# A change to a kernel

A Trainium2 kernel in raw Bass. Each change is traced through the code before it is run; then its result is given, and at the end why.

## The inputs

The reference program's inputs, by name, type and shape:

~~~text
x: float32 [8, 512, 512]
ctx_1024: float32 [8, 120, 512]
L0_xattn_Wk: float32 [512, 512]
L0_xattn_Wv: float32 [512, 512]
L0_xattn_bv: float32 [512]
L0_xattn_Wq: float32 [512, 512]
L0_xattn_bq: float32 [512]
L0_xattn_Wo: float32 [512, 512]
L0_xattn_bo: float32 [512]
L0_ffn_Wg: float32 [512, 8]
L0_ffn_bg: float32 [8]
L0_ffn_W1: float32 [8, 512, 512]
L0_ffn_b1: float32 [8, 512]
L0_ffn_W2: float32 [8, 512, 512]
L0_ffn_b2: float32 [8, 512]
~~~

## The kernel

This version passes the check below. Parts that the changes do not touch are left out, as marked.

~~~python
import concourse.bass as bass
from concourse import mybir
from contextlib import ExitStack
F32 = mybir.dt.float32
F16 = mybir.dt.float16
I32 = mybir.dt.int32
ALU = mybir.AluOpType
ACT = mybir.ActivationFunctionType
AX = mybir.AxisListType
P = 128
D = 512
C = D // P
B = 8
S = 512
# ... lines 15 to 20 stand in the diff
U = 8
G = 4
NTURN = NT // U
ROW = D + 4
SPAN = P + T
DUMMY = E * SPAN
NJ = (T + E * (P - 1)) // P
R = 3
NJTURN = NJ // R
OOB = T + 1
NW = 2 * C
WSCALE = 64.0
# ... lines 33 to 36 left out
def need(eng, sem, value):
    if not (isinstance(value, int) and value <= 0):
        eng.wait_ge(sem, value)
def wait_apart(eng, sem, value, waits):
    if isinstance(value, int):
        return need(eng, sem, value)
    eng.wait_ge(sem, value)
    eng.sem_inc(waits, 1)
class Count:
    def __init__(self, sem, base=0):
        self.sem, self.base, self.n = sem, base, 0
    def inc(self, ins):
        self.n += 1
        return ins.then_inc(self.sem, 1)
    @property
    def value(self):
        return self.base + self.n
def is_tile(t):
    return not isinstance(t, int) or 0 <= t < NT
def build(nc, x, ctx_in, Wk, Wv, bv, Wq, bq, Wo, bo, Wg, bg, W1, b1, W2, b2, out):
# ... lines 57 to 60 left out
    with ctx:
        def sb(name, shape, dt=F32):
            return ctx.enter_context(nc.sbuf_tensor(name, shape, dt))
        def sem(name):
            return ctx.enter_context(nc.semaphore(name))
        wall = sb("expert_weights", [P, (E * NW + GAP) * D])
        w_split = wall[:, :].bitcast(F16)
        w_of = wall[:, GAP * D:].rearrange("p (e m n) -> p e m n", e=E, m=2)
# ... lines 69 to 95 stand in the diff
        std1 = sb("std_x", [P, NT])
        negm1 = sb("neg_mean_x", [P, NT])
        nmr1 = sb("neg_mean_rstd_x", [P, NT])
# ... lines 99 to 106 stand in the diff
        zm = sb("gate_max", [P, G])
        pick = sb("expert_one_hot", [P, G, E], F16)
        picks = sb("group_picks", [P, E], F16)
        seen = sb("picks_seen", [P, 2, E], F16)
        slot_i = sb("slot_index", [P, U], I32)
        negj = sb("minus_tile_rows", [P, NJ])
# ... lines 113 to 115 left out
        jota = sb("tile_numbers", [P, NJ])
        eota = sb("expert_numbers", [P, E])
        table = sb("tile_table", [P, 3, NJ], I32)
        rows = work[:, 0:U * ROW].rearrange("p (u r) -> p u r", u=U)
# ... lines 120 to 123 left out
        probT = [work[0:K, rest + 3 * D + 2 * P + P * n:rest + 3 * D + 2 * P + P * (n + 1)] for n in range(2)]
# ... lines 125 to 127 left out
        bv_bc, bo_cb = (work[:, C * D + D * n:C * D + D * (n + 1)].rearrange("p (c t) -> p c t", c=C) for n in range(2))
# ... lines 129 to 134 left out
        wv_sb, wo_sb = (w_of[:, 5, m, :].rearrange("p (c n) -> p c n", c=C) for m in range(2))
# ... lines 136 to 151 left out
        bank = [ctx.enter_context(nc.psum_tensor(f"bank{n}", [P, D], F32)) for n in range(8)]
        ld = {n: sem(f"loaded_{n}") for n in ("ctx", "wv", "wo", "wg", "bias", "bo", "bg")}
# ... lines 154 to 162 left out
        consts = sem("constants_ready")
        pool_seq = sem("pool_sequence")
        dve_seq = sem("vector_sequence")
        pool_waits = sem("pool_waits_passed")
        dve_waits = sem("vector_waits_passed")
# ... lines 168 to 170 left out
        pre_dve = sem("preparation_copies_dve")
# ... lines 172 to 174 left out
        scal1 = sem("scales_of_x")
# ... lines 176 to 184 left out
        x1_done = sem("x1_done")
        stats2 = sem("stats_of_x1")
# ... lines 187 to 194 left out
        row_in = [sem(f"row_tile_loaded_{r}") for r in range(R)]
# ... lines 196 to 201 left out
        hb_done = sem("hidden_biased")
        g_done = sem("gelu_done")
        tg_done = sem("gelu_transposed")
        gh_done = sem("geluT_hi_copied")
        gl_done = sem("geluT_lo_done")
# ... lines 207 to 213 stand in the diff
            return len(jobs) - count
        J_KQ = job("both", C)
        J_BIAS = job("dve")
        J_GSUM = job("dve")
        J_CTX = job("both", B)
        J_WOT = job("act", C)
        J_OV = job("both", C)
        J_U = job("act")
        J_WOG = job("act")
        J_KEYS = [job("act") for _ in range(C)]
        J_WVG = job("act")
# ... lines 225 to 233 left out
        def copied(eng, n):
            if jobs[n] != "both":
                eng.wait_ge(pre_act if jobs[n] == "act" else pre_dve, copies(jobs[n], n))
            else:
                eng.wait_ge(pre_dve, copies("dve", n))
        block = ctx.enter_context(nc.Block())
        @block.sync
        def _(sp):
            def chunked(w):
                return w.rearrange("(c p) n -> p c n", p=P)
            def load_expert(e, loaded):
                for m, w in enumerate((W1, W2)):
                    sp.dma_start(wall[:, bass.ds((e * NW + m * C + GAP) * D, C * D)].rearrange("p (c n) -> p c n", c=C),
                                 w[bass.ds(e, 1)].rearrange("e (c p) n -> p (e c) n", p=P)).then_inc(loaded, 16)
# ... lines 248 to 256 left out
            sp.dma_start(ctx_nat[0:K, :, :], ctx_in.rearrange("b k d -> k b d")).then_inc(ld["ctx"], 16)
            load_group(1)
            sp.dma_start(wo_sb, chunked(Wo)).then_inc(ld["wo"], 16)
            load_group(2)
            sp.dma_start(wv_sb, chunked(Wv)).then_inc(ld["wv"], 16)
# ... lines 262 to 267 left out
            sp.wait_ge(stats1, NT)
            load_expert(NEARLY - 2, w_early[NEARLY - 2])
            sp.wait_ge(pre_mm, J_WVG + 1)
            load_expert(NEARLY - 1, w_early[NEARLY - 1])
            def load_x(t, u):
                need(sp, x1_done, 2 * t - 2 * U + 2)
                sp.dma_start(xs[:, u, :], x_rows[bass.ds(t * P, P), :]).then_inc(x_in[u], 16)
            for u in range(U):
                if u == C:
                    sp.wait_ge(pre_mm, NJOBS)
                    sp.wait_ge(pre_dve, copies("dve"))
# ... lines 279 to 283 left out
            for u in range(U):
                sp.wait_ge(x1_done, 2 * (NT - U + u) + 2)
                sp.dma_start(xs[:, u, :], chunked((W1, W2)[u // C][E - 1])[:, u % C, :]).then_inc(w_last[u], 16)
                if u == C:
                    sp.wait_ge(s_done, NT)
# ... lines 289 to 293 left out
            def load_rows(j, r):
                sp.wait_ge(res_ready, j + 1)
                start = sp.value_load(table[0:1, 0, bass.ds(j, 1)], min_val=0, max_val=DUMMY)
                sp.dma_start(rrow[r], routed[bass.ds(start, P), :]).then_inc(row_in[r], 16)
            for r in range(R):
                load_rows(r, r)
            sp.wait_ge(pv_done, NT)
# ... lines 301 to 305 left out
        def _(pool):
            seq = Count(pool_seq)
            def link(ins):
                seq.inc(ins)
                pool.wait_ge(pool_seq, seq.value)
            pool.sem_inc(res_ready, R)
            nc.gpsimd.memset(ones_f[:, :], 1.0).then_inc(consts, 1)
            nc.gpsimd.memset(ones_h[:, :], 1.0).then_inc(consts, 1)
            nc.gpsimd.memset(half[:, :], -0.5).then_inc(consts, 1)
            nc.gpsimd.memset(key_bias[:, :], 0.0).then_inc(consts, 1)
            nc.gpsimd.iota(seen[:, 0, :], pattern=[[SPAN // P, E]], base=1, channel_multiplier=0,
                           allow_small_or_imprecise_dtypes=True).then_inc(consts, 1)
            link(nc.gpsimd.memset(ident[:, :], 0.0))
            nc.gpsimd.affine_select(out=ident[:, :], in_=ident[:, :], compare_op=ALU.not_equal, fill=1.0, base=0,
                                    pattern=[[-1, P]], channel_multiplier=1).then_inc(consts, 1)
            link(nc.gpsimd.memset(before[:, :], 1.0))
            nc.gpsimd.affine_select(out=before[:, :], in_=before[:, :], compare_op=ALU.is_gt, fill=0.0, base=0,
                                    pattern=[[1, P]], channel_multiplier=-1).then_inc(consts, 1)
            nc.gpsimd.iota(base_row[:, :], pattern=[[SPAN, E]], base=P, channel_multiplier=0,
                           allow_small_or_imprecise_dtypes=True).then_inc(consts, 1)
            nc.gpsimd.iota(first_pick[:, :], pattern=[[-1, E]], base=E, channel_multiplier=0,
                           allow_small_or_imprecise_dtypes=True).then_inc(consts, 1)
            nc.gpsimd.iota(jota[:, :], pattern=[[1, NJ]], base=0, channel_multiplier=0,
                           allow_small_or_imprecise_dtypes=True).then_inc(consts, 1)
# ... lines 330 to 335 stand in the diff
            link(nc.gpsimd.memset(pad_row[:, D + 2:D + 3].bitcast(I32), OOB))
            ids = rows[:, :, D + 2].bitcast(I32)
            for e in range(E + 1):
                pool.dma_start(routed[SPAN * e:SPAN * e + P, :], pad_row).then_inc(pad_out, 16)
            pool.wait_ge(stats1, NT)
# ... lines 341 to 346 stand in the diff
            pool.wait_ge(pre_dve, copies("dve"))
            link(nc.gpsimd.iota(ids, pattern=[[P, U]], base=0, channel_multiplier=1))
# ... lines 349 to 365 stand in the diff
                for j in range(G * g, G * (g + 1)):
                    pool.indirect_dma_start(routed, bass.IndirectOffsetOnAxis(ap=slot_i[:, j:j + 1], axis=0),
                                            rows[:, j, :], None).then_inc(sent[j], 16)
            def renumber(c, i, g):
                gs = slice(G * g, G * (g + 1))
                for j in range(G * g, G * (g + 1)):
                    wait_apart(pool, sent[j], i * 16 + 16, pool_waits)
                c.inc(nc.gpsimd.tensor_scalar(ids[:, gs], ids[:, gs], float(P * U), 1.0, ALU.add, ALU.mult))
                wait_apart(pool, pool_seq, c.value, pool_waits)
# ... lines 375 to 384 left out
            per_turn = 2 * 5
# ... lines 386 to 390 left out
            def xhat(j, r, turn):
                wait_apart(pool, row_in[r], 16 * turn + 16, pool_waits)
                wait_apart(pool, tx2_done, j, pool_waits)
                nc.gpsimd.tensor_scalar(xn2, rrow[r][:, 0:D], rrow[r][:, D:D + 1], rrow[r][:, D + 1:D + 2],
                                        ALU.add, ALU.mult).then_inc(xn2_ready, 1)
            def residual(j, r, turn):
                wait_apart(pool, out_sent[r], 16 * turn, pool_waits)
                ex = pool.value_load(table[0:1, 2, bass.ds(j, 1)], min_val=0, max_val=(E - 1) * D)
                nc.gpsimd.tensor_copy(out_id[:, r:r + 1], rrow[r][:, D + 2:D + 3].bitcast(I32))
                nc.gpsimd.tensor_tensor(res[r], rrow[r][:, 0:D], vals[:, bass.ds(ex, D)],
                                        ALU.add).then_inc(res_ready, 1)
            def send(j, r):
                wait_apart(pool, out_done, j + 1, pool_waits)
# ... lines 404 to 424 left out
        def _(act):
            chunk_rows = "(c p) -> c p"
            act.dma_start(brow12[0:C, :], bq.rearrange(chunk_rows, p=P)).then_inc(ld["bias"], 16)
            act.dma_start(brow12[C:2 * C, :], bv.rearrange(chunk_rows, p=P)).then_inc(ld["bias"], 16)
            act.dma_start(brow12[2 * C:3 * C, :], bo.rearrange(chunk_rows, p=P)).then_inc(ld["bias"], 16)
# ... lines 430 to 432 left out
            def copy(n, dst, src, scale=1.0):
                assert jobs[n] in ("act", "both")
                act.wait_ge(pre_mm, n + 1)
                nc.scalar.activation(dst, src, ACT.Copy, scale=scale).then_inc(pre_act, 1)
            def high(n):
                need(act, low_done, n - GAP + 1)
                nc.scalar.activation(w_split[:, bass.ds(n * 2 * D, D)], wall[:, bass.ds((n + GAP) * D, D)],
                                     ACT.Copy, scale=WSCALE).then_inc(high_done, 1)
            for k in range(C):
                n = J_KQ + k
                copy(n, kq[:, 0, k, :], bank[n % 8][:, :], WSCALE)
            for b in range(B):
                n = J_CTX + b
                copy(n, ctxT[:, 0, :, K * b:K * (b + 1)], bank[n % 8][:, 0:C * K].rearrange("p (c s) -> p c s", c=C))
            for k in range(C):
                n = J_WOT + k
                copy(n, woT[:, k, :], bank[n % 8][:, :])
            for k in range(C):
                n = J_OV + k
# ... lines 452 to 470 stand in the diff
                n = J_KEYS[m]
                c, h = m // 2, m % 2
                dst = keys[:, :].rearrange("p (b c k) -> p b c k", b=B, c=C)[:, 4 * h:4 * h + 4, c, 0:K]
                copy(n, dst, bank[n % 8][:, 0:4 * K].rearrange("p (b k) -> p b k", b=4), SCALE / WSCALE)
                if m % C == 0:
                    act.wait_ge(w_early[2 + m // C], 32)
                for q in range(2):
                    high(2 * NW + 2 * m + q)
            act.wait_ge(consts, NCONST)
# ... lines 480 to 486 stand in the diff
                    high(n)
            def normalise(t, j, turn):
                act.wait_ge(x_in[j], turn * 16 + 16)
                need(act, tx_done, t)
                nc.scalar.activation(xn, xs[:, j, :], ACT.Identity, bias=nmr1[:, bass.ds(t, 1)],
                                     scale=rstd1[:, bass.ds(t, 1)]).then_inc(xn_ready, 1)
            def xT(t, j):
                act.wait_ge(tx_done, t + 1)
                need(act, s_done, t - 1)
                nc.scalar.activation(xnT[j % 2], bank[0][:, :].rearrange("p (c t) -> p c t", c=C),
                                     ACT.Copy).then_inc(xT_done, 1)
            def exp(t, j):
                act.wait_ge(s_read, 2 * t + 2)
                need(act, pt_done, t - 1)
                nc.scalar.activation(prob[j % 2], bank[2 + j % 2][:, 0:K], ACT.Exp, bias=negmax[:, j:j + 1],
                                     accum_out=rowsum[:, j:j + 1]).then_inc(exp_done, 1)
            def pT(t, j):
# ... lines 504 to 509 stand in the diff
                if is_tile(k + 1):
                    normalise(k + 1, (j + 1) % U, turn + (j + 1) // U)
                if is_tile(k - 1):
# ... lines 513 to 519 stand in the diff
            act.wait_ge(w_late, 32)
            with act.Fori(1, NTURN) as i:
                for j in range(U):
                    step(i * U + j - 1, (j - 1) % U, i + (j - 1) // U)
                    if j % G == G - 1:
                        high(NEARLY * NW + 2 * (i - 1) + j // G)
            for n in range(NEARLY * NW + 2 * (NTURN - 1), E * NW):
                k = NT - 1 + n - (NEARLY * NW + 2 * (NTURN - 1))
                if k < NT + 2:
                    step(k, k % U, k // U)
                if n >= (E - 1) * NW:
                    act.wait_ge(w_last[n % NW], 16)
                high(n)
            nc.scalar.activation(rinv[:, 0:1], half[:, 0:1], ACT.Gelu)
            for u in range(U):
                act.wait_ge(sent[u], 16 * NTURN)
            def x2T_high(j):
# ... lines 537 to 560 left out
        def _(dve):
            seq = Count(dve_seq)
            def link(ins):
                seq.inc(ins)
                dve.wait_ge(dve_seq, seq.value)
# ... lines 566 to 568 left out
            def low_part(n, a, src, scale=1.0):
                assert jobs[n] == "both"
                dve.wait_ge(pre_act, copies("act", n))
                nc.vector.scalar_tensor_tensor(a[1], src, scale, a[0], ALU.mult, ALU.subtract).then_inc(pre_dve, 1)
            def moments_of_x(n):
# ... lines 574 to 576 left out
                dve.wait_ge(dve_seq, seq.value)
                for u in range(M):
                    nc.vector.bn_aggr(mv1[:, M * n + u, :], stats[:, u, :]).then_inc(stats1, 1)
                dve.wait_ge(stats1, M * (n + 1))
            moments_of_x(0)
            for k in range(C):
                n = J_KQ + k
                low_part(n, [kq[:, h, k, :] for h in range(2)], bank[n % 8][:, :], WSCALE)
                if k == 1:
                    moments_of_x(1)
            n = J_BIAS
            ready(n)
            nc.vector.tensor_copy(bcol[:, :], bank[n % 8][:, 0:3 * C]).then_inc(pre_dve, 1)
            dve.wait_ge(pre_dve, copies("dve", J_BIAS))
# ... lines 591 to 597 stand in the diff
                low_part(n, [ctxT[:, h, :, K * b:K * (b + 1)] for h in range(2)],
                     bank[n % 8][:, 0:C * K].rearrange("p (c s) -> p c s", c=C))
            def low(n):
                dve.wait_ge(high_done, n + 1)
                nc.vector.scalar_tensor_tensor(w_split[:, bass.ds(n * 2 * D + D, D)], wall[:, bass.ds((n + GAP) * D, D)],
                                               WSCALE, w_split[:, bass.ds(n * 2 * D, D)], ALU.mult,
# ... lines 604 to 606 left out
            for n in range(2, NT // M):
                moments_of_x(n)
                if n == 5:
                    dve.wait_ge(pre_mm, J_CTX + B)
                    link(nc.vector.tensor_copy(bv_bc, bcol[:, C:2 * C].unsqueeze(2).to_broadcast([P, C, P])))
                    link(nc.vector.tensor_copy(bo_cb, bcol[:, 2 * C:3 * C].unsqueeze(2).to_broadcast([P, C, P])))
                    k = 0
                    low_part(J_OV + k, [ov[:, h, k, :] for h in range(2)], bank[(J_OV + k) % 8][:, :], WSCALE)
                if 6 <= n < 6 + C - 1:
                    k = n - 5
                    low_part(J_OV + k, [ov[:, h, k, :] for h in range(2)], bank[(J_OV + k) % 8][:, :], WSCALE)
                for m in range(at_group[n]):
                    low(n_low + m)
                    if n == NT // M - 1 and m == 1:
                        dve.wait_ge(rows_split, 1)
                        nc.vector.scalar_tensor_tensor(row_split[:, 1, :, :], row_weights[:, :, :], WSCALE,
                                                       row_split[:, 0, :, :], ALU.mult, ALU.subtract)\
                            .then_inc(rows_split, 1)
                n_low += at_group[n]
# ... lines 626 to 645 stand in the diff
                ready(n)
                nc.vector.scalar_tensor_tensor(vals[0:K, D * b:D * (b + 1)], bank[n % 8][0:K, :], 1.0 / WSCALE,
                                               val_bias[0:K, :], ALU.mult, ALU.add).then_inc(pre_dve, 1)
# ... lines 649 to 655 stand in the diff
                    dve.wait_ge(dve_seq, c.value)
                def over_e(a):
                    return a.unsqueeze(2).to_broadcast([P, G, E])
                def over_t(a):
                    return a.unsqueeze(1).to_broadcast([P, G, E])
                dve.wait_ge(scal2, n + 1)
                link(nc.vector.tensor_reduce(zm[:, :], zl[:, :, :], AX.X, ALU.max))
                link(nc.vector.tensor_tensor(zt[:, :, :], zl[:, :, :], over_e(zm[:, :]), ALU.is_equal))
                link(nc.vector.tensor_tensor(zt[:, :, :], zt[:, :, :], over_t(first_pick[:, :]), ALU.mult))
                link(nc.vector.tensor_reduce(zm[:, :], zt[:, :, :], AX.X, ALU.max))
                nc.vector.tensor_tensor(pick[:, :, :], over_t(first_pick[:, :]), over_e(zm[:, :]),
                                        ALU.is_equal).then_inc(picked, 1)
            def place(c, n, g):
                gs = slice(G * g, G * (g + 1))
                def link(ins):
                    c.inc(ins)
                    dve.wait_ge(dve_seq, c.value)
                dve.wait_ge(ranked, n + 1)
                link(nc.vector.tensor_tensor(zt[:, :, :], bank[1][:, 0:G * E].rearrange("p (t e) -> p t e", t=G),
                                             pick[:, :, :], ALU.mult))
                with nc.allow_low_precision(reason="row numbers and counts below 64 are exact"):
                    nc.vector.tensor_reduce(slot_i[:, gs], zt[:, :, :], AX.X, ALU.add).then_inc(slotted, 1)
                    link(nc.vector.tensor_reduce(picks[:, :], pick[:, :, :].rearrange("p t e -> p e t"), AX.X,
                                                 ALU.add))
# ... lines 680 to 716 stand in the diff
                if is_tile(k - 1):
                    read_scores(k - 1, (j - 1) % U)
                if is_tile(k - 3):
                    mixed(c, k - 3, (j - 3) % U, turn if j >= 3 else turn - 1)
                if j % G == G - 1 and is_tile(k - 7):
# ... lines 722 to 728 stand in the diff
                for j in range(U):
                    step(c, i * U + j, j, i)
                    if j % G == G - 1:
                        low(NEARLY * NW + 2 * (i - 1) + j // G)
                assert c.n == per_turn, c.n
            c = Count(dve_seq, start + (NTURN - 1) * per_turn)
            n_low = NEARLY * NW + 2 * (NTURN - 1)
            for k in range(NT, NT + U):
                step(c, k, k % U, k // U)
                for n in range((1, 1, 3, 1, 0, 0, 0, 0)[k - NT]):
                    low(n_low)
                    n_low += 1
            def link(ins):
                c.inc(ins)
                dve.wait_ge(dve_seq, c.value)
# ... lines 744 to 764 left out
            for n, width in ((1, NW * 2 * D), (2, D)):
                ins = nc.vector.tensor_scalar(table[:, n, :], tv[:, 0, :], float(E - 1), float(width), ALU.min, ALU.mult)
                if n == 1:
                    link(ins)
                else:
                    ins.then_inc(tabled, 1)
# ... lines 771 to 776 left out
            def bias(j):
                ex = dve.value_load(table[0:1, 2, bass.ds(j, 1)], min_val=0, max_val=(E - 1) * D)
                dve.wait_ge(h_done, j + 1)
                dve.wait_ge(g_done, j)
                nc.vector.scalar_tensor_tensor(hid, bank[1][:, :], 1.0 / WSCALE, keys[:, bass.ds(ex, D)], ALU.mult,
                                               ALU.add).then_inc(hb_done, 1)
# ... lines 783 to 790 left out
            def finish(j, r):
                dve.wait_ge(y_done, j + 1)
                dve.wait_ge(res_ready, j + 1 + R)
                nc.vector.scalar_tensor_tensor(res[r], bank[3][:, :], 1.0 / WSCALE, res[r], ALU.mult,
                                               ALU.add).then_inc(out_done, 1)
            def step(j, r):
                if not isinstance(j, int) or j + 1 < NJ:
                    bias(j + 1)
                if not isinstance(j, int) or j + 2 < NJ:
                    x2T_low(j + 2)
                finish(j, r)
                if not isinstance(j, int) or j + 1 < NJ:
                    gT_low(j + 1)
# ... lines 804 to 813 left out
        def _(pe):
            mm = nc.tensor.matmul
# ... lines 816 to 819 left out
            for e in range(C):
                pe.wait_ge(wkq_in[e], 32)
                for k in range(C):
                    last = mm(bank[(J_KQ + k) % 8][:, :], wk_sb[:, e, P * k:P * (k + 1)], wq_sb[:, e, :],
                              start=(e == 0), stop=(e == C - 1))
                    if e == C - 1:
                        last.then_inc(pre_mm, 1)
            pe.wait_ge(consts, NCONST)
            pe.wait_ge(ld["bias"], 48)
            n = J_BIAS
            nc.tensor.transpose(bank[n % 8][:, 0:3 * C], brow12[:, :], ident[0:3 * C, 0:3 * C]).then_inc(pre_mm, 1)
            pe.wait_ge(ld["wg"], 16)
            n = J_GSUM
            for e in range(C):
                last = mm(bank[n % 8][:, 0:E], ones_f[:, :], wg_sb[:, e, :], start=(e == 0), stop=(e == C - 1))
            last.then_inc(pre_mm, 1)
            pe.wait_ge(ld["ctx"], 16)
            for b in range(B):
                n = J_CTX + b
                free(n)
                for c in range(C):
                    last = nc.tensor.transpose(bank[n % 8][:, K * c:K * (c + 1)], ctx_nat[0:K, b, P * c:P * (c + 1)],
                                               ident[0:K, 0:K])
                last.then_inc(pre_mm, 1)
            pe.wait_ge(ld["wo"], 16)
            for k in range(C):
                n = J_WOT + k
                free(n)
                for c in range(C):
                    last = nc.tensor.transpose(bank[n % 8][:, P * c:P * (c + 1)], wo_sb[:, c, P * k:P * (k + 1)],
                                               ident[:, :])
                last.then_inc(pre_mm, 1)
            def small(n, i, w, cols, width):
                k, e = i // C, i % C
                return mm(bank[n % 8][:, width * k:width * (k + 1)], w[:, e, P * k:P * (k + 1)], cols[e],
                          start=(e == 0), stop=(e == C - 1))
# ... lines 856 to 860 left out
            free(J_U)
            free(J_WOG)
            bq_cols = [bcol[:, e:e + 1] for e in range(C)]
            wg_cols = [wg_mid[:, e, :] for e in range(C)]
            for k in range(C):
                n = J_OV + k
                free(n)
                for e in range(C):
# ... lines 869 to 875 stand in the diff
            for k in range(C):
                copied(pe, J_KQ + k)
            for b in range(B):
                copied(pe, J_CTX + b)
            copied(pe, J_WOG)
            free(J_WVG)
            wo_cols = [wo_gate[:, e, :] for e in range(C)]
            for c in range(C):
                for h in range(2):
                    n = J_KEYS[2 * c + h]
                    free(n)
                    for k in range(C):
                        for u, v in PARTS:
                            last = mm(bank[n % 8][:, 0:4 * K], kq[:, u, k, P * c:P * (c + 1)],
# ... lines 890 to 896 stand in the diff
            pe.wait_ge(rows_split, 2)
            for h in range(2):
                n = J_KB + h
# ... lines 900 to 906 stand in the diff
            n = J_VB
            free(n)
            pe.wait_ge(dve_seq, 6 * M + 2)
            for e in range(C):
                last = mm(bank[n % 8][:, :], bv_bc[:, e, :], woT[:, e, :], start=(e == 0), stop=(e == C - 1))
            last.then_inc(pre_mm, 1)
# ... lines 913 to 929 stand in the diff
            for b in range(B):
                n = J_VAL + b
                free(n)
                for k in range(C):
                    for u, v in PARTS:
                        last = mm(bank[n % 8][0:K, :], ctxT[:, u, k, K * b:K * (b + 1)], ov[:, v, k, :],
                                  start=(k == 0 and u + v == 0), stop=(k == C - 1 and u == 1))
                last.then_inc(pre_mm, 1)
            pe.wait_ge(pre_act, copies("act"))
            pe.wait_ge(pre_dve, copies("dve"))
            def transpose_x(t, j):
                pe.wait_ge(xn_ready, t + 1)
                need(pe, xT_done, t)
                for c in range(C):
                    last = nc.tensor.transpose(bank[0][:, P * c:P * (c + 1)], xn[:, P * c:P * (c + 1)], ident[:, :])
                last.then_inc(tx_done, 1)
            def scores(t, j, b):
                pe.wait_ge(xT_done, t + 1)
                for c in range(C):
                    mm(bank[2 + j % 2][:, 0:P], xnT[j % 2][:, c, :], keys[:, bass.ds((b * C + c) * P, P)],
                       start=(c == 0), stop=False)
                mm(bank[2 + j % 2][:, 0:P], ones_f[0:1, :], key_bias[0:1, bass.ds(b * P, P)],
                   start=False, stop=True).then_inc(s_done, 1)
            def transpose_p(t, j):
                pe.wait_ge(exp_done, t + 1)
                need(pe, x1_done, 2 * t - 3)
                nc.tensor.transpose(bank[4 + j % 2][0:K, 0:P], prob[j % 2], ident[:, :]).then_inc(pt_done, 1)
# ... lines 957 to 963 stand in the diff
                pe.wait_ge(picked, n + 1)
                o = bank[1][:, 0:G * E]
                mm(o, before[:, :], pick[:, :, :].rearrange("p t e -> p (t e)"), start=True, stop=False)
                for q in range(G - 1):
                    mm(bank[1][:, E * (q + 1):E * G], ones_h[:, :], pick[:, q:q + 1, :].to_broadcast([P, G - 1 - q, E]),
                       start=False, stop=False)
                mm(o, ones_h[:, :], seen[:, g:g + 1, :].to_broadcast([P, G, E]), start=False, stop=True)\
                    .then_inc(ranked, 1)
            def step(k, j, turn):
                if is_tile(k):
                    transpose_x(k, j)
                if is_tile(k - 1):
                    scores(k - 1, (j - 1) % U, 2 * turn + (j - 1) // G)
                if is_tile(k - 2):
                    transpose_p(k - 2, (j - 2) % U)
                if is_tile(k - 3):
                    mix(k - 3, (j - 3) % U, 2 * turn + (j - 3) // G)
                if j % G == 0 and is_tile(k - 8):
                    rank(2 * turn + (j - 8) // G, (j - 8) // G % 2)
# ... lines 983 to 990 left out
            mm(bank[1][:, 0:E], ones_h[:, :], seen[:, 0, :], start=True, stop=True).then_inc(counted, 1)
            pe.wait_ge(tabled, 1)
            pe.wait_ge(low_done, E * NW)
            def transpose_x2(j):
                pe.wait_ge(xn2_ready, j + 1)
                pe.wait_ge(x2l_done, j)
                for c in range(C):
                    last = nc.tensor.transpose(bank[0][:, P * c:P * (c + 1)], xn2[:, P * c:P * (c + 1)], ident[:, :])
                last.then_inc(tx2_done, 1)
            def product(o, a, first, low_ready, j):
# ... lines 1001 to 1005 left out
                for c in range(C):
                    last = mm(o, a[:, 1, c, :], w_split[:, bass.ds(first + 2 * c * D, D)], start=False, stop=(c == C - 1))
                return last
            def up(j, ex):
                pe.wait_ge(x2h_done, j + 1)
                pe.wait_ge(hb_done, j)
                product(bank[1][:, :], x2T, ex, x2l_done, j).then_inc(h_done, 1)
            def transpose_g(j):
                pe.wait_ge(g_done, j + 1)
                pe.wait_ge(gl_done, j)
                for c in range(C):
                    last = nc.tensor.transpose(bank[2][:, P * c:P * (c + 1)], gel[:, P * c:P * (c + 1)], ident[:, :])
                last.then_inc(tg_done, 1)
            def down(j, ex):
                pe.wait_ge(gh_done, j + 1)
                pe.wait_ge(out_done, j)
                product(bank[3][:, :], gelT, ex + C * 2 * D, gl_done, j).then_inc(y_done, 1)
            def experts(j, n):
                return nc.values_load_multi_w_load_instructions(
                    table[0:1, 1, bass.ds(j, n)], engines=[mybir.EngineType.PE], min_val=0,
                    max_val=(E - 1) * NW * 2 * D,
                    skip_runtime_bounds_check_because="the table is made from expert numbers held to E - 1")[1]
            transpose_x2(0)
            up(0, experts(0, 1)[0])
            transpose_x2(1)
            transpose_g(0)
            def step(j, ex, ex_before):
                up(j, ex)
# ... lines 1034 to 1044 stand in the diff
            down(NJ - 2, ex[1])
            transpose_g(NJ - 1)
            down(NJ - 1, ex[2])
_INS = ["x", "ctx_1024", "L0_xattn_Wk", "L0_xattn_Wv", "L0_xattn_bv", "L0_xattn_Wq", "L0_xattn_bq", "L0_xattn_Wo",
        "L0_xattn_bo", "L0_ffn_Wg", "L0_ffn_bg", "L0_ffn_W1", "L0_ffn_b1", "L0_ffn_W2", "L0_ffn_b2"]
# ... lines 1050 to 1063 left out
~~~

## The check

Each version is built for the chip and then run in the instruction-level simulator with its race detector on. The run must end, and the outputs must be finite and agree with the reference within bounds. A version can fail by a data race, a semaphore race, a deadlock, NaN or inf, wrong values, a read of memory that it has not written, or a refusal by the build. The simulator fills memory that was never written with NaN and refuses most reads of bytes that still belong to an earlier tile.

## Change 1, to the kernel above

~~~diff
--- before.py
+++ after.py
@@ -15,6 +15,7 @@
 K = 120
 E = 8
 T = B * S
+EM = E + 1
 EPS = 1e-5
 SCALE = float(D) ** -0.5
 NT = T // P
@@ -69,27 +70,28 @@
         keys = sb("keys_then_b1", [P, B * C * P])
         vals = sb("values_then_b2", [P, B * D])
         work = sb("work", [P, U * ROW + 4 * D])
-        key_bias = sb("key_bias_and_value_gates", [1 + E, B * P])
-        val_gate = sb("value_gate_columns", [K, B * E])
+        key_bias = sb("key_bias_and_value_gates", [1 + EM, B * P])
+        val_gate = sb("value_gate_columns", [K, B * EM])
         ident = sb("identity", [P, P])
         ones_f = sb("ones_f32", [P, P])
         ones_h = sb("ones_f16", [P, P], F16)
         before = sb("strictly_before", [P, P], F16)
         wg_sb = sb("gate_weights", [P, C, E])
         bg_bc = sb("gate_bias", [P, E])
-        wg_mid = sb("gate_weights_centred", [P, C, E])
-        vg_bias = sb("value_gate_bias", [P, E])
+        wg_mid = sb("gate_weights_centred", [P, C, EM])
+        vg_bias = sb("value_gate_bias", [P, EM])
         base_row = sb("expert_base_rows", [P, E])
         first_pick = sb("first_pick_rank", [P, E])
         half = sb("minus_half", [P, NT])
         brow12 = sb("bias_rows", [3 * C, P])
         bcol = sb("bias_columns", [P, 3 * C])
-        wo_gate = sb("wo_gate", [P, C, E])
-        row_weights = sb("row_weights", [P, C, 1 + E])
-        row_split = sb("row_weights_split", [P, 2, C, 1 + E], F16)
+        wo_gate = sb("wo_gate", [P, C, EM])
+        row_weights = sb("row_weights", [P, C, 1 + EM])
+        row_split = sb("row_weights_split", [P, 2, C, 1 + EM], F16)
         stats = sb("stats", [P, U, 6])
         mv1 = sb("mean_var_x", [P, NT, 2])
-        mv2 = sb("mean_var_x1", [P, U, 2])
+        sum_sq = sb("square_sums_x1", [P, U])
+        squares = sb("squares_unused", [P, D], mybir.dt.bfloat16)
         ve1 = sb("var_eps_x", [P, NT])
         ve2 = sb("var_eps_x1", [P, U])
         rstd1 = sb("rstd_x", [P, NT])
@@ -99,8 +101,8 @@
         negmax = sb("neg_row_max", [P, U])
         rowsum = sb("row_sums", [P, U])
         rinv = sb("row_sum_inverses", [P, U])
-        za = sb("gate_from_x", [P, U, E])
-        z = sb("gate_logits", [P, U, E])
+        za = sb("gate_and_mean_from_x", [P, NT * EM])
+        z = sb("gate_and_mean", [P, U, EM])
         zs = sb("gate_logits_scaled", [P, G, E])
         zl = sb("gate_logits_biased", [P, G, E])
         zt = sb("gate_scratch", [P, G, E])
@@ -207,7 +209,7 @@
         y_done = sem("expert_product_done")
         out_done = sem("output_tile_ready")
         out_sent = [sem(f"output_sent_{r}") for r in range(R)]
-        NCONST = 13
+        NCONST = 14
         jobs = []
         def job(eng, count=1):
             jobs.extend([eng] * count)
@@ -330,6 +332,7 @@
             nc.gpsimd.iota(negj[:, :], pattern=[[-P, NJ]], base=-P - DUMMY, channel_multiplier=0,
                            allow_small_or_imprecise_dtypes=True).then_inc(consts, 1)
             nc.gpsimd.memset(cum[:, :, :], 0.0).then_inc(consts, 1)
+            nc.gpsimd.memset(wg_mid[:, :, E], -1.0 / D).then_inc(consts, 1)
             nc.gpsimd.iota(eota[:, :], pattern=[[1, E]], base=0, channel_multiplier=0,
                            allow_small_or_imprecise_dtypes=True).then_inc(consts, 1)
             link(nc.gpsimd.memset(pad_row, 0.0))
@@ -341,6 +344,8 @@
             link(nc.gpsimd.tensor_scalar(ve1[:, :], mv1[:, :, 1], EPS, 1.0, ALU.add, ALU.mult))
             link(nc.gpsimd.tensor_tensor(rstd1[:, :], ve1[:, :], half[:, :], ALU.pow))
             link(nc.gpsimd.tensor_scalar(negm1[:, :], mv1[:, :, 0], -1.0, 0.0, ALU.mult, ALU.add))
+            nc.gpsimd.tensor_scalar(za[:, :].rearrange("p (t e) -> p t e", t=NT)[:, :, E], negm1[:, :], 1.0, 0.0, ALU.mult,
+                                    ALU.add).then_inc(scal1, 1)
             nc.gpsimd.tensor_tensor(nmr1[:, :], negm1[:, :], rstd1[:, :], ALU.mult).then_inc(scal1, 1)
             nc.gpsimd.tensor_tensor(std1[:, :], ve1[:, :], rstd1[:, :], ALU.mult).then_inc(scal1, 1)
             pool.wait_ge(pre_mm, NJOBS)
@@ -349,17 +354,17 @@
             link(nc.gpsimd.memset(rows[:, :, D + 3], 0.0))
             def scale(c, n, g):
                 gs = slice(G * g, G * (g + 1))
-                wait_apart(pool, stats2, n + 1, pool_waits)
-                c.inc(nc.gpsimd.tensor_scalar(ve2[:, gs], mv2[:, gs, 1], EPS, 1.0, ALU.add, ALU.mult))
+                wait_apart(pool, stats2, G * n + G, pool_waits)
+                c.inc(nc.gpsimd.tensor_scalar(ve2[:, gs], sum_sq[:, gs], 1.0 / D, EPS, ALU.mult, ALU.add))
                 wait_apart(pool, pool_seq, c.value, pool_waits)
                 c.inc(nc.gpsimd.tensor_tensor(rows[:, gs, D + 1], ve2[:, gs], half[:, 0:G], ALU.pow))
                 wait_apart(pool, pool_seq, c.value, pool_waits)
-                c.inc(nc.gpsimd.tensor_tensor(zs[:, :, :], z[:, gs, :],
+                c.inc(nc.gpsimd.tensor_scalar(rows[:, gs, D], z[:, gs, E], 1.0, 0.0, ALU.mult, ALU.add))
+                c.inc(nc.gpsimd.tensor_tensor(zs[:, :, :], z[:, gs, 0:E],
                                               rows[:, gs, D + 1].unsqueeze(2).to_broadcast([P, G, E]), ALU.mult))
                 wait_apart(pool, pool_seq, c.value, pool_waits)
                 nc.gpsimd.tensor_tensor(zl[:, :, :], zs[:, :, :], bg_bc[:, :].unsqueeze(1).to_broadcast([P, G, E]),
                                         ALU.add).then_inc(scal2, 1)
-                c.inc(nc.gpsimd.tensor_scalar(rows[:, gs, D], mv2[:, gs, 0], -1.0, 0.0, ALU.mult, ALU.add))
                 wait_apart(pool, pool_seq, c.value, pool_waits)
             def route(n, g):
                 wait_apart(pool, slotted, n + 1, pool_waits)
@@ -452,19 +457,20 @@
                 copy(n, ov[:, 0, k, :], bank[n % 8][:, :], WSCALE)
                 if k == 0:
                     act.wait_ge(w_early[0], 32)
+                if k == C - 1:
+                    n = J_U
+                    copy(n, row_weights[:, :, 0], bank[n % 8][:, 0:C], SCALE)
+                    n = J_WOG
+                    copy(n, wo_gate[:, :, :], bank[n % 8][:, 0:C * EM].rearrange("p (c e) -> p c e", c=C))
                 for m in range(2):
                     high(2 * k + m)
-            n = J_U
-            copy(n, row_weights[:, :, 0], bank[n % 8][:, 0:C], SCALE)
-            n = J_WOG
-            copy(n, wo_gate[:, :, :], bank[n % 8][:, 0:C * E].rearrange("p (c e) -> p c e", c=C))
             act.wait_ge(w_early[1], 32)
             for n in range(NW, 2 * NW):
                 high(n)
             for m in range(2 * C):
                 if m == C:
                     n = J_WVG
-                    copy(n, row_weights[:, :, 1:1 + E], bank[n % 8][:, 0:C * E].rearrange("p (c e) -> p c e", c=C))
+                    copy(n, row_weights[:, :, 1:1 + EM], bank[n % 8][:, 0:C * EM].rearrange("p (c e) -> p c e", c=C))
                     act.wait_ge(pre_act, copies("act", J_WVG))
                     nc.scalar.activation(row_split[:, 0, :, :], row_weights[:, :, :], ACT.Copy, scale=WSCALE)\
                         .then_inc(rows_split, 1)
@@ -480,7 +486,7 @@
             for h in range(2):
                 n = J_KB + h
                 copy(n, key_bias[:, :].rearrange("o (b k) -> o b k", b=B)[:, 4 * h:4 * h + 4, 0:K],
-                     bank[n % 8][0:1 + E, 0:4 * K].rearrange("p (b k) -> p b k", b=4), 1.0 / WSCALE)
+                     bank[n % 8][0:1 + EM, 0:4 * K].rearrange("p (b k) -> p b k", b=4), 1.0 / WSCALE)
             for e in range(NEARLY - 2, NEARLY):
                 act.wait_ge(w_early[e], 32)
                 for n in range(e * NW, (e + 1) * NW):
@@ -504,6 +510,11 @@
                 act.wait_ge(pt_done, t + 1)
                 need(act, pv_done, t - 1)
                 nc.scalar.activation(probT[j % 2], bank[4 + j % 2][0:K, 0:P], ACT.Copy).then_inc(pT_done, 1)
+            def spread(t, j):
+                act.wait_ge(x1_done, 2 * t + 2)
+                need(act, stats2, t)
+                nc.scalar.activation(squares[:, :], rows[:, j, 0:D], ACT.Square, bias=z[:, j, E:EM],
+                                     accum_out=sum_sq[:, j:j + 1]).then_inc(stats2, 1)
             def step(k, j, turn):
                 if is_tile(k):
                     xT(k, j)
@@ -513,7 +524,11 @@
                     exp(k - 1, (j - 1) % U)
                 if is_tile(k - 2):
                     pT(k - 2, (j - 2) % U)
-            act.wait_ge(scal1, 2)
+                if is_tile(k - 4) and (j - 4) % G < G - 1:
+                    spread(k - 4, (j - 4) % U)
+                if is_tile(k - 3) and (j - 3) % G == G - 1:
+                    spread(k - 3, (j - 3) % U)
+            act.wait_ge(scal1, 3)
             act.wait_ge(pre_mm, NJOBS)
             for k in range(-1, U - 1):
                 step(k, k % U, k // U)
@@ -591,7 +606,7 @@
             n = J_GSUM
             ready(n)
             dve.wait_ge(ld["wg"], 16)
-            nc.vector.scalar_tensor_tensor(wg_mid[:, :, :], bank[n % 8][:, 0:E].unsqueeze(1).to_broadcast([P, C, E]),
+            nc.vector.scalar_tensor_tensor(wg_mid[:, :, 0:E], bank[n % 8][:, 0:E].unsqueeze(1).to_broadcast([P, C, E]),
                                            -1.0 / D, wg_sb[:, :, :], ALU.mult, ALU.add).then_inc(pre_dve, 1)
             for b in range(B):
                 n = J_CTX + b
@@ -626,20 +641,20 @@
             assert n_low == (NEARLY - 2) * NW
             keys4 = keys[:, :].rearrange("p (b c k) -> p b c k", b=B, c=C)
             for c in range(C):
-                link(nc.vector.tensor_copy(keys4[:, :, c, K:P], wg_mid[:, c:c + 1, :].to_broadcast([P, B, E])))
+                link(nc.vector.tensor_copy(keys4[:, :, c, K:P], wg_mid[:, c:c + 1, 0:E].to_broadcast([P, B, E])))
             n = J_VB
             ready(n)
             dve.wait_ge(ld["bo"], 16)
             nc.vector.tensor_tensor(val_bias, bank[n % 8][:, :], bo_bc, ALU.add).then_inc(pre_dve, 1)
             n = J_VGB
             ready(n)
-            nc.vector.tensor_copy(vg_bias[:, :], bank[n % 8][:, 0:E]).then_inc(pre_dve, 1)
+            nc.vector.tensor_copy(vg_bias[:, :], bank[n % 8][:, 0:EM]).then_inc(pre_dve, 1)
             dve.wait_ge(pre_dve, copies("dve", J_VGB))
             n = J_VG
             ready(n)
             nc.vector.tensor_tensor(val_gate[:, :].rearrange("p (b e) -> p b e", b=B),
-                                    bank[n % 8][0:K, 0:B * (1 + E)].rearrange("p (b e) -> p b e", b=B)[:, :, 1:1 + E],
-                                    vg_bias[0:K, :].unsqueeze(1).to_broadcast([K, B, E]), ALU.add).then_inc(pre_dve, 1)
+                                    bank[n % 8][0:K, 0:B * (1 + EM)].rearrange("p (b e) -> p b e", b=B)[:, :, 1:1 + EM],
+                                    vg_bias[0:K, :].unsqueeze(1).to_broadcast([K, B, EM]), ALU.add).then_inc(pre_dve, 1)
             dve.wait_ge(pad_out, 16 * (E + 1))
             for b in range(B):
                 n = J_VAL + b
@@ -649,7 +664,7 @@
                 for m in range(2):
                     low((NEARLY - 2) * NW + 2 * b + m)
             dve.wait_ge(ld["bg"], 16)
-            dve.wait_ge(scal1, 2)
+            dve.wait_ge(scal1, 3)
             def pick_experts(c, n, g):
                 def link(ins):
                     c.inc(ins)
@@ -680,37 +695,20 @@
                 link(nc.vector.tensor_tensor(seen[:, 1 - g, :], seen[:, g, :], picks[:, :], ALU.add))
             def read_scores(t, j):
                 dve.wait_ge(s_done, t + 1)
-                nc.vector.tensor_scalar(za[:, j, :], bank[2 + j % 2][:, K:P], std1[:, bass.ds(t, 1)], None,
+                nc.vector.tensor_scalar(za[:, bass.ds(t * EM, E)], bank[2 + j % 2][:, K:P], std1[:, bass.ds(t, 1)], None,
                                         ALU.mult).then_inc(s_read, 1)
                 nc.vector.tensor_reduce(negmax[:, j:j + 1], bank[2 + j % 2][:, 0:K], AX.X, ALU.max,
                                         negate=True).then_inc(s_read, 1)
-            def moments(c, t, j):
-                dve.wait_ge(x1_done, 2 * t + 2)
-                c.inc(nc.vector.bn_stats(stats[:, j, :], rows[:, j, 0:D]))
-                return c.value
-            def mean_var(c, j, taken):
-                wait_apart(dve, dve_seq, taken, dve_waits)
-                ins = nc.vector.bn_aggr(mv2[:, j, :], stats[:, j, :])
-                if j % G == G - 1:
-                    ins.then_inc(stats2, 1)
-                else:
-                    c.inc(ins)
             def mixed(c, t, j, turn):
-                if j % G > 0:
-                    taken = moments(c, t - 1, j - 1)
                 dve.wait_ge(exp_done, t + 1)
                 c.inc(nc.vector.reciprocal(rinv[:, j:j + 1], rowsum[:, j:j + 1]))
                 dve.wait_ge(dve_seq, c.value)
                 dve.wait_ge(pv_done, t + 1)
-                nc.vector.scalar_tensor_tensor(z[:, j, :], bank[4 + j % 2][:, P:P + E], rinv[:, j:j + 1],
-                                               za[:, j, :], ALU.mult, ALU.add).then_inc(x1_done, 1)
+                nc.vector.scalar_tensor_tensor(z[:, j, :], bank[4 + j % 2][:, P:P + EM], rinv[:, j:j + 1],
+                                               za[:, bass.ds(t * EM, EM)], ALU.mult, ALU.add).then_inc(x1_done, 1)
                 need(dve, sent[j], 16 * turn)
                 nc.vector.scalar_tensor_tensor(rows[:, j, 0:D], bank[6 + j % 2][:, :], rinv[:, j:j + 1],
                                                xs[:, j, :], ALU.mult, ALU.add).then_inc(x1_done, 1)
-                if j % G > 0:
-                    mean_var(c, j - 1, taken)
-                if j % G == G - 1:
-                    mean_var(c, j, moments(c, t, j))
             def step(c, k, j, turn):
                 if j % G == 1 and is_tile(k - 9):
                     place(c, 2 * turn + (j - 9) // G, (j - 9) // G % 2)
@@ -722,7 +720,7 @@
                     pick_experts(c, 2 * turn + (j - 7) // G, (j - 7) // G % 2)
             for k in range(U):
                 step(seq, k, k, 0)
-            per_turn = U + 2 * U - 2 + 2 * (4 + 3)
+            per_turn = U + 2 * (4 + 3)
             start = seq.value
             with dve.Fori(1, NTURN) as i:
                 c = Count(dve_seq, start + i * per_turn - per_turn)
@@ -869,7 +867,7 @@
                     last = mm(bank[n % 8][:, :], wv_sb[:, e, P * k:P * (k + 1)], woT[:, e, :],
                               start=(e == 0), stop=(e == C - 1))
                     last_u = small(J_U, C * k + e, wk_sb, bq_cols, 1)
-                    last_wog = small(J_WOG, C * k + e, wo_sb, wg_cols, E)
+                    last_wog = small(J_WOG, C * k + e, wo_sb, wg_cols, EM)
                 last.then_inc(pre_mm, 1)
             last_u.then_inc(pre_mm, 1)
             last_wog.then_inc(pre_mm, 1)
@@ -890,7 +888,7 @@
                                       ctxT[:, v, k, 4 * K * h:4 * K * (h + 1)],
                                       start=(k == 0 and u + v == 0), stop=(k == C - 1 and u == 1))
                         if c < C // 2:
-                            last_wvg = small(J_WVG, C * (2 * c + h) + k, wv_sb, wo_cols, E)
+                            last_wvg = small(J_WVG, C * (2 * c + h) + k, wv_sb, wo_cols, EM)
                     last.then_inc(pre_mm, 1)
                     if 2 * c + h == C - 1:
                         last_wvg.then_inc(pre_mm, 1)
@@ -900,7 +898,7 @@
                 free(n)
                 for k in range(C):
                     for u, v in PARTS:
-                        last = mm(bank[n % 8][0:1 + E, 0:4 * K], row_split[:, u, k, :],
+                        last = mm(bank[n % 8][0:1 + EM, 0:4 * K], row_split[:, u, k, :],
                                   ctxT[:, v, k, 4 * K * h:4 * K * (h + 1)],
                                   start=(k == 0 and u + v == 0), stop=(k == C - 1 and u == 1))
                 last.then_inc(pre_mm, 1)
@@ -913,17 +911,17 @@
             n = J_VGB
             free(n)
             for e in range(C):
-                mm(bank[n % 8][:, 0:E], bv_bc[:, e, :], wo_gate[:, e, :], start=(e == 0), stop=False)
+                mm(bank[n % 8][:, 0:EM], bv_bc[:, e, :], wo_gate[:, e, :], start=(e == 0), stop=False)
             for e in range(C):
-                last = mm(bank[n % 8][:, 0:E], bo_cb[:, e, :], wg_mid[:, e, :], start=False, stop=(e == C - 1))
+                last = mm(bank[n % 8][:, 0:EM], bo_cb[:, e, :], wg_mid[:, e, :], start=False, stop=(e == C - 1))
             last.then_inc(pre_mm, 1)
             n = J_VG
             free(n)
             for h in range(2):
                 copied(pe, J_KB + h)
             for b in range(B):
-                last = nc.tensor.transpose(bank[n % 8][0:K, (1 + E) * b:(1 + E) * (b + 1)], key_bias[:, P * b:P * b + K],
-                                           ident[0:1 + E, 0:1 + E])
+                last = nc.tensor.transpose(bank[n % 8][0:K, (1 + EM) * b:(1 + EM) * (b + 1)], key_bias[:, P * b:P * b + K],
+                                           ident[0:1 + EM, 0:1 + EM])
             last.then_inc(pre_mm, 1)
             for k in range(C):
                 copied(pe, J_OV + k)
@@ -957,7 +955,7 @@
             def mix(t, j, b):
                 pe.wait_ge(pT_done, t + 1)
                 need(pe, x1_done, 2 * t - 2)
-                mm(bank[4 + j % 2][:, P:P + E], probT[j % 2], val_gate[:, bass.ds(b * E, E)], start=True, stop=True)
+                mm(bank[4 + j % 2][:, P:P + EM], probT[j % 2], val_gate[:, bass.ds(b * EM, EM)], start=True, stop=True)
                 mm(bank[6 + j % 2][:, :], probT[j % 2], vals[0:K, bass.ds(b * D, D)], start=True, stop=True)\
                     .then_inc(pv_done, 1)
             def rank(n, g):
@@ -1034,11 +1032,11 @@
                 transpose_x2(j + 1)
                 down(j - 1, ex_before)
                 transpose_g(j)
-            assert (NJ - 3) % R == 0
-            with pe.Fori(0, (NJ - 3) // R) as i:
-                ex = experts(i * R, R + 1)
-                for r in range(1, R + 1):
-                    step(i * R + r, ex[r], ex[r - 1])
+            assert (NJ - 3) % (2 * R) == 0
+            with pe.Fori(0, (NJ - 3) // (2 * R)) as i:
+                ex = experts(i * 2 * R, 2 * R + 1)
+                for r in range(1, 2 * R + 1):
+                    step(i * 2 * R + r, ex[r], ex[r - 1])
             ex = experts(NJ - 3, 3)
             step(NJ - 2, ex[1], ex[0])
             up(NJ - 1, ex[2])
~~~

### Trace

1. The diff, in order.
- `EM = 9`. `key_bias`, `wg_mid`, `vg_bias`, `wo_gate`, `row_weights` and `row_split` gain one column or row, and `val_gate` one column for each of the B batches. `mv2` goes; `sum_sq`, `squares` come. `za` becomes [P, 288], `z` [P, 8, 9].
- `NCONST` 14; a Pool memset of `wg_mid[:, :, E]`; a Pool write of the `za` mean columns, `scal1` now 3.
- Pool `scale`: waits on `stats2` at `G * n + G`, reads `sum_sq` and `z`.
- ACT: the J_U and J_WOG copies move up; `spread` is added, with two calls in `step`.
- DVE: `moments` and `mean_var` go; `mixed`, `read_scores` and `per_turn` change.
- PE: widths E to EM in banks; the final expert loop is unrolled by six.

2. Constants. The increments on `consts` are ones_f, ones_h, half, key_bias, seen, ident, before, base_row, first_pick, jota, negj, cum and eota, which is 13. The new memset makes 14, equal to `NCONST`. DVE writes `wg_mid[:, :, 0:E]`, bytes apart from column E. PE has waited `consts` at `NCONST` before any `small` product.

3. Widths. J_WOG uses 4 * 9 = 36 columns. J_VG uses 8 * 10 = 80 columns, with a 10-row input and `ident[0:10, 0:10]`. `mix` writes columns 128 to 136 of a 512-column bank. All stay in one bank. The ninth column carries -1/D through Wo, Wv, bv and bo, so it is minus the mean of the attention output. Adding `negm1` from `za` gives minus the mean of x1, which is the bias `spread` needs. `1.0 / D` times the square sum plus EPS is then variance plus EPS. The values agree.

4. `za`. Tile t uses columns 9t to 9t+8. DVE writes 9t to 9t+7, Pool wrote 9t+8 after a link on `negm1`, and DVE waits `scal1` at 3. Three increments exist: `za`, `nmr1`, `std1`. ACT waits for 3 as well. Ordered.

5. Moved copies. Does `act.wait_ge(pre_mm, J_U + 1)`, earlier by two `high` calls, form a cycle? PE increments for J_U after the J_OV loop and needs nothing from those `high` calls in the printed lines. The `pre_act` order stays OV, U, WOG. No cycle shows.

6. Counters. Pool `scale` has four `c.inc` before and after, plus one in `renumber`: five per group, matching `per_turn = 2 * 5`. DVE per turn has eight reciprocals, and per group four links in `pick_experts` and three in `place`: 8 + 2 * 7 = 22, equal to `U + 2 * (4 + 3)`. The assertion `c.n == per_turn` holds.

7. Reuse of `z`. Can DVE rewrite `z[:, j]` for tile t+8 while ACT or Pool still reads tile t's? For group n, DVE runs `pick_experts` at step 4n+7, waiting `scal2` at n+1. That follows Pool's reads, which follow all four `spread` increments. The first overwrite is at step 4n+11. Closed. `sum_sq[:, j]` is rewritten only after `x1_done` for t+8, itself after `sent[j]`, after Pool's read. `squares` is guarded by `need(act, stats2, t)`.

8. Schedule of `spread` by hand. At k = 4, 5, 6 the first call takes tiles 0, 1, 2, and at k = 6 the second call also takes tile 3. At k = 7 neither condition holds. At k = 8 tile 4 comes. `stats2` therefore rises in tile order. At k = 6 the wait is `x1_done` at 8, from DVE `mixed(3)` in its step 6; that needs `pv_done` 4, which needs `pT(3)`, issued by ACT in its step 5. Pipeline intact.

9. Middle trip. In the Fori with i = 2, j = 3, k is 18 and the slot is 2. The first call has (2-4) % 4 = 2, below 3, so it takes tile 14, slot 6. The second has (2-3) % 4 = 3, so it takes tile 15, slot 7. Correct; group 3 is complete with `stats2` at 16.

10. Last trips. The Fori ends with i = 3, j = 7: k = 30, tiles 26 and 27, `stats2` = 28. Then the static tail runs with `k = NT - 1 + n - (...)`, starting at 31, under the guard `if k < NT + 2:`, that is k < 34. The diff leaves this guard alone.
- k = 31, j = 7: no spread.
- k = 32, j = 0: tile 28, `stats2` = 29.
- k = 33, j = 1: tile 29, `stats2` = 30.
- k = 34, which would take tiles 30 and 31, never calls `step`.
Before the change ACT's last stage was `pT(k - 2)`, which finishes tile 31 at k = 33; the new stage reaches back differently and needs one further step.

11. Could another line supply the two missing increments? `stats2` is incremented only in `spread` now, since the DVE increment in `mean_var` was removed. `spread` is a new name, so the unchanged left-out lines cannot call it. The count stops at 30.

12. Who waits? Pool `scale(7, 1)` waits `stats2` at 4 * 7 + 4 = 32. Its call is in left-out lines, but the DVE side is printed: at k = 35, j = 3, `is_tile(28)` holds and n = 2 * 4 + (3 - 7) // 4 = 7, so `pick_experts` waits `scal2` at 8. That increment comes only after Pool's `scale` for group 7. ACT continues its `high` calls and stops at the latest at `act.wait_ge(sent[u], 16 * NTURN)` for slots 4 to 7, whose last rows come from `route` of group 7. Pool waits on ACT, while DVE and ACT wait on Pool.

13. Remaining places. PE loop: NJ = 5112 // 128 = 39, and 36 % 6 = 0, so 6 trips. `experts(30, 7)` reads table columns 30 to 36, and the steps cover tiles 1 to 36. Then `experts(36, 3)` and `step(37)` follow, complete. Whether seven loaded values fit PE's registers is not shown. SBUF growth is about 2 KB per partition; the total cannot be formed from the printed lines.

14. Weighing. Widths, constants, sequence counts and buffer reuse hold. The shortage of two `stats2` increments occurs on every schedule: 30 against 32. The forecast is a hang in the last group, with no earlier fault found.

Verdict before the run: it deadlocks (chance of passing: 3 in 100).

### Result

The version deadlocked.

~~~text
DeadlockException: Deadlock detected!
simulate(): machine quiescent with 30 timeline(s) still parked — deadlock:
  core 0 I-1400: parked on SemWait { wait: SyncWait { sync_type: semaphore, id: 127, ant_name: Some("weights_lo_done"), wait_mode: sem_ge_imm, wait_value: Some(60), wait_reg: None }, receive_overhead_ns: 8 }
  core 0 I-2197: parked on SemWait { wait: SyncWait { sync_type: semaphore, id: 165, ant_name: Some("logits_ready"), wait_mode: sem_ge_imm, wait_value: Some(8), wait_reg: None }, receive_overhead_ns: 7 }
  core 0 I-262: parked on SemWait { wait: SyncWait { sync_type: semaphore, id: 173, ant_name: Some("rows_routed_4"), wait_mode: sem_ge_imm, wait_value: Some(64), wait_reg: None }, receive_overhead_ns: 0 }
[cut]
~~~

## Trying a fix

Step 10 found it: `if k < NT + 2:` ends before k = 34. The cut message agrees: `logits_ready` parked at 8 is step 12's last group, and `rows_routed_4` at 64 is 16 * NTURN. A repair must issue ACT's step 34, supplying spread for tiles 30 and 31.

~~~diff
--- before.py
+++ after.py
@@ -541,5 +541,5 @@
             for n in range(NEARLY * NW + 2 * (NTURN - 1), E * NW):
                 k = NT - 1 + n - (NEARLY * NW + 2 * (NTURN - 1))
-                if k < NT + 2:
+                if k < NT + 3:
                     step(k, k % U, k // U)
                 if n >= (E - 1) * NW:
~~~

At k = 34 the older stages are outside the tile range, and the two calls take tiles 30 and 31, so `stats2` reaches 32. The last wait, `x1_done` at 64, comes from DVE's `mixed(31)` in step 34, before that step's `low` calls, so no new cycle shows. The static loop likely reaches k = 34, though NEARLY is left out. A race or wrong value in the final phase, hidden by the hang, remains the main risk. Chance of passing: 88 in 100.

The patched version passed the check.

The run confirms that the patch cures the fault: the group 7 count is completed and no race or wrong value shows behind the hang (the patched version was not run on a chip). It gives up nothing of the change. "A repair must issue ACT's step 34" is too narrow, since the two missing `spread` calls are what the wait needs. The forecast's guess that the static loop reaches k = 34 held.

## Why change 1 failed

The deciding rule comes from the code: a wait needs increments that add up to the value it names, so a drain has to run until every stage has taken its last tile. Here `spread` takes tile 30 with a lag of four steps and tile 31 with a lag of three, both at k = 34. Before the change, ACT's last stage, `pT(k - 2)`, finished tile 31 at k = 33, and DVE took the moments itself. A chip would hang too; the semaphore arithmetic is the same there (not run).

The trace in hindsight. The forecast was right, and by the real cause; steps 10 to 12 decided it. Step 12 rested on the left-out call of `scale`; the parked wait on "logits_ready" at 8 supports it. Its bound for ACT, "stops at the latest at" the `sent` waits, also holds: the park on "weights_lo_done" at 60 is likely ACT's earlier stop in `high`, where it waits for DVE's `low` and so for Pool only through DVE. Step 13 left open whether the PE can hold seven loaded values; the patched version keeps that loop and passes, so the build accepts it.

To carry over. When a stage is added to a software pipeline or moved to another engine, check that engine's drain guard against the last step at which the stage still has a tile to take, and count the increments through the last tile against the last wait.
